# A change to a kernel

A Trainium2 kernel in raw Bass. Each change is traced through the code before it is run; then its result is given, and at the end why.

## The inputs

From the reference program:

~~~python
kernel_name = 'mk_flamingo_gated_d1_seqx_r8_f01f62'
~~~

The reference program's inputs, by name, type and shape:

~~~text
x: float32 [4, 256, 256]
fside_BxS2xS2_0: float32 [4, 256, 256]
ctx_1024: float32 [4, 256, 128]
g_xattn: float32 [1]
g_ffn: float32 [1]
L0_ffn_expert_wealth: float32 [8]
L0_ffn_conf_W: float32 [8, 256]
L0_ffn_conf_b: float32 [8]
L0_ffn_base_gate: float32 [256, 896]
L0_ffn_base_up: float32 [256, 896]
L0_ffn_base_down: float32 [896, 256]
L0_ffn_gate_A: float32 [8, 256, 64]
L0_ffn_gate_B: float32 [8, 64, 896]
L0_ffn_up_A: float32 [8, 256, 64]
L0_ffn_up_B: float32 [8, 64, 896]
L0_ffn_down_A: float32 [8, 896, 64]
L0_ffn_down_B: float32 [8, 64, 256]
~~~

## The kernel

This version passes the check below. Parts that the changes do not touch are left out, as marked.

~~~python
from contextlib import ExitStack
import concourse.bass as bass
from concourse import mybir
ALU = mybir.AluOpType
ACT = mybir.ActivationFunctionType
F32 = mybir.dt.float32
F32R = mybir.dt.float32r
I32 = mybir.dt.int32
U32 = mybir.dt.uint32
BF16 = mybir.dt.bfloat16
AX_X = mybir.AxisListType.X
P = 128
# ... lines 13 to 18 left out
def pair_tiles(pairs, groups):
    return (pairs + groups * (P - 1)) // P
def products_of(m):
    def split_product(outs, hi, lo, whi, wlo, first, last):
        n = len(outs)
        for i in range(n):
            m.matmul(outs[i], hi, whi[i], start=first, stop=False, skip_group_check=True)
        for i in range(n):
            m.matmul(outs[i], hi, wlo[i], start=False, stop=False, skip_group_check=True)
        for i in range(n):
            ins = m.matmul(outs[i], lo, whi[i], start=False, stop=last, skip_group_check=True)
# ... lines 30 to 36 stand in the diff
    I = base_gate.shape[1]
    ER = E * R
    SCALING = 16.0 / 64.0
    TB = S // P
    NT = NB * TB
    HC, EC, IC = H // P, ER // P, I // P
    IH = I // 2
    K = 2
    NG = K * NT
    PAIRS = NG * P
    G = E // GE
    GR = GE * R
    PT = pair_tiles(PAIRS, G)
    assert yg.shape[0] == PAIRS + PT * P and GR == P and NG * P == 2 * NB * S
    assert PT % 2 == 1
    assert TB == 2 and HC == 2 and I2 == P and ER == 512 and IH <= 512 and fside.shape[1] == S
    stack = ExitStack()
    with stack:
        def sem(name):
            return stack.enter_context(nc.semaphore(name))
        def sb(name, shape, dt=F32, scope=stack):
            return scope.enter_context(nc.sbuf_tensor(name, shape, dt))
        def ps(name, shape, dt=F32, scope=stack):
            return scope.enter_context(nc.psum_tensor(name, shape, dt))
        xs_all = sb("x_resid", [P, NT, H])
        ident = sb("ident", [P, P])
        identb = sb("identb", [P, P], BF16)
        WB_hi = sb("WB_hi", [P, 2, G, I], F32R)
        WB_lo = sb("WB_lo", [P, 2, G, I], F32R)
        WA_hi = sb("WA_hi", [P, HC, 2, G, GR], F32R)
        WA_lo = sb("WA_lo", [P, HC, 2, G, GR], F32R)
        WdA_hi = sb("WdA_hi", [P, IC, G, GR], F32R)
        WdA_lo = sb("WdA_lo", [P, IC, G, GR], F32R)
# ... lines 70 to 76 stand in the diff
        mask = sb("mask", [P, PT, GE])
        share = sb("share", [P, K, NT])
        warm = sb("warm", [P, 1])
        gates = sb("gates", [P, 2])
        base_scope = ExitStack()
        Wbase_hi = sb("Wbase_hi", [P, 2, HC, I], F32R, base_scope)
        Wbase_lo = sb("Wbase_lo", [P, 2, HC, I], F32R, base_scope)
        part1 = ExitStack()
        with part1:
            def s1(name, shape, dt=F32):
                return sb(name, shape, dt, part1)
            ones = s1("ones", [P, P])
            bst = s1("bst", [P, NT, 6])
            mv = s1("mv", [P, NT, 2])
            rstd = s1("rstd", [P, NT])
# ... lines 92 to 94 left out
            am1 = s1("am1", [P, NB, 4])
# ... lines 96 to 113 left out
            bids = s1("bids", [P, NT, E])
            eq = s1("eq", [P, NT, E])
            pick = s1("pick", [P, K, NT, E])
            pickb = s1("pickb", [P, NG, G], BF16)
            gp = s1("gp", [P, NG, G])
            par = s1("par", [P, NG])
# ... lines 120 to 122 left out
            place = s1("place", [P, NG, G])
            placef = s1("placef", [P, NG])
            ptile = s1("ptile", [P, NG])
            prow = s1("prow", [P, NG])
            csum = s1("csum", [P, 3, 2 * G])
            tiles_g = s1("tiles_g", [P, G])
            start_g = s1("start_g", [P, G])
# ... lines 130 to 142 stand in the diff
            key = s1("key", [P, NT])
            tiebreak = s1("tiebreak", [P, E])
            dif = s1("dif", [P, NT])
            quant = ExitStack()
            with quant:
                q1 = sb("q1", [P, 4, NB, H], F32, quant)
                q2 = sb("q2", [P, NB, 4, I2], F32, quant)
                q1i = sb("q1i", [P, 2, 4, H], BF16, quant)
                q1T = sb("q1T", [P, 2, 2, HC, S], BF16, quant)
                q2i = q1i[:, :, 0:2, :].rearrange("p r i (a q) -> p r (i a) q", a=2)
                q2T = q1T[:, :, :, 0, :]
                hq = sb("hq", [P, 2, TB, S], F32, quant)
                wrow = sb("wrow", [P, 2, S], F32, quant)
                diag = sb("diag", [P, 4, P], F32, quant)
            quant = ExitStack()
            with quant:
                sb("x2_rows", [P, 2, NB, H], F32, quant)
                x2T_hi = sb("x2T_hi", [P, NB, HC, S], F32R, quant)
                x2T_lo = sb("x2T_lo", [P, NB, HC, S], F32R, quant)
# ... lines 162 to 173 stand in the diff
            xa = s2("xa", [P, 2, GE, R])
            xaT_hi = s2("xaT_hi", [P, 2, P], F32R)
            xaT_lo = s2("xaT_lo", [P, 2, P], F32R)
            Wd_hi = s2("Wd_hi", [P, IC, H + GR], F32R)
            Wd_lo = s2("Wd_lo", [P, IC, H + GR], F32R)
            gb = s2("gb", [P, I])
            hbuf = s2("hbuf", [P, I])
            hT_hi = s2("hT_hi", [P, IC, P], F32R)
            hT_lo = s2("hT_lo", [P, IC, P], F32R)
            zb = s2("zb", [P, GE, R])
# ... lines 184 to 196 stand in the diff
        X2 = [A[3], A[4], A[5], A[7]]
        psum = ExitStack()
        with psum:
            Ab = [ps(f"bankb{i}", [P, 1024], BF16, psum) for i in range(8)]
        psum = ExitStack()
        with psum:
            pG = ps("pG", [P, 2, 512], F32, psum)
            pU = ps("pU", [P, 2, 512], F32, psum)
            pT = ps("pT", [P, 2, 512], F32, psum)
            pY = ps("pY", [P, 512], F32, psum)
# ... lines 207 to 210 left out
        d_raw = [sem(f"d_raw{i}") for i in range(RING)]
        s_ident, s_identb, s_ones, s_tiebreak = sem("s_ident"), sem("s_identb"), sem("s_ones"), sem("s_tiebreak")
        s_whi, s_wlo = sem("s_whi"), sem("s_wlo")
        s_stat, s_var, s_std, s_rstd, s_xn = sem("s_stat"), sem("s_var"), sem("s_std"), sem("s_rstd"), sem("s_xn")
# ... lines 215 to 221 stand in the diff
        s_ratio2, s_sq2, s_srs2 = sem("s_ratio2"), sem("s_sq2"), sem("s_srs2")
        s_diag2, s_bc2, s_inv2 = sem("s_diag2"), sem("s_bc2"), sem("s_inv2")
        s_scaled2, s_clip2, s_q2i, s_q2Tp, s_q2T = sem("s_scaled2"), sem("s_clip2"), sem("s_q2i"), sem("s_q2Tp"), sem("s_q2T")
# ... lines 225 to 237 left out
        d_xin, d_y = sem("d_xin"), sem("d_y")
# ... lines 239 to 242 left out
        s_A, s_xac, s_xaT, s_xahi, s_xalo = sem("s_A"), sem("s_xac"), sem("s_xaT"), sem("s_xahi"), sem("s_xalo")
        s_g, s_u, s_silu, s_h = sem("s_g"), sem("s_u"), sem("s_silu"), sem("s_h")
        s_hT, s_hhi, s_hlo = sem("s_hT"), sem("s_hhi"), sem("s_hlo")
# ... lines 246 to 254 stand in the diff
        def add(moves, hi, lo, width):
            chunks.append((moves, hi, lo, width))
        def add_rows(source, hi, lo):
            for i in range(2):
                cols = slice(i * IH, (i + 1) * IH)
                add([(view(len(chunks))[:, 0:IH], source[:, cols])], hi[:, cols], lo[:, cols], IH)
        for gu, w in enumerate((base_gate, base_up)):
            for c in range(HC):
                add_rows(w[c * P:(c + 1) * P, :], Wbase_hi[:, gu, c, :], Wbase_lo[:, gu, c, :])
        for c in range(HC):
            for gu, w in enumerate((gate_A, up_A)):
                add([(view(len(chunks)).rearrange("p (e r) -> p e r", e=E), w[:, c * P:(c + 1) * P, :].rearrange("e h r -> h e r"))],
                    WA_hi[:, c, gu].rearrange("p g r -> p (g r)"), WA_lo[:, c, gu].rearrange("p g r -> p (g r)"), ER)
        CH_A = len(chunks)
        for gu, w in enumerate((gate_B, up_B)):
# ... lines 270 to 272 left out
        for c in range(IC):
            add([(view(len(chunks)).rearrange("p (e r) -> p e r", e=E), down_A[:, c * P:(c + 1) * P, :].rearrange("e i r -> i e r"))],
# ... lines 275 to 280 left out
        for c0 in range(0, IC, 2):
            c1 = min(c0 + 2, IC)
            w = (c1 - c0) * H
            add([(view(len(chunks))[:, 0:w].rearrange("p (c h) -> p c h", h=H),
                  base_down[c0 * P:c1 * P, :].rearrange("(c p) h -> p c h", p=P))],
                Wd_hi[:, c0:c1, 0:H], Wd_lo[:, c0:c1, 0:H], w)
        NCH = len(chunks)
        landed = []
        for n in range(NCH):
            landed.append((landed[n - RING] if n >= RING else 0) + 16 * len(chunks[n][0]))
        PRE = NT - 2
        def results(b, k):
            g0 = (k * NT + TB * b) * P
            return yg[g0:g0 + TB * P, :].rearrange("(t p) h -> p t h", p=P)
        def factors_bank(b, w):
            return A[4] if b == 0 and w == 1 else A[b]
        block = stack.enter_context(nc.Block())
        @block.sync
        def _(sp):
            xv = x.rearrange("b (j p) h -> p (b j) h", p=P)
            for b in range(NB):
                sp.dma_start(xs_all[:, 2 * b:2 * b + 2, :], xv[:, 2 * b:2 * b + 2, :]).then_inc(d_x[b], 16)
            for n, (moves, _, _, _) in enumerate(chunks):
                if n >= RING:
# ... lines 305 to 317 stand in the diff
        def _(pool):
            g = nc.gpsimd
# ... lines 320 to 328 left out
            g.affine_select(out=before[:, :], in_=before[:, :], compare_op=ALU.is_ge, fill=0.0, base=-1,
                            pattern=[[1, P]], channel_multiplier=-1).then_inc(s_before, 1)
# ... lines 331 to 336 stand in the diff
                g.memset(tiebreak[:, e:e + 1], float(E - e)).then_inc(s_tiebreak, 1)
            g.iota(icol[:, :], pattern=[[1, P]], base=0, channel_multiplier=0).then_inc(s_iota, 1)
            g.iota(irow[:, :], pattern=[[1, 1]], base=0, channel_multiplier=1).then_inc(s_iota, 1)
            g.iota(ipad[:, :], pattern=[[P, PT]], base=PAIRS, channel_multiplier=1).then_inc(s_iota, 1)
            def split_lo(n):
                _, hi, lo, width = chunks[n]
                src = raw[:, n % RING, 0:width]
                if n >= CH_1:
                    src = src.rearrange("p (c h) -> p c h", h=H)
                pool.wait_ge(s_whi, n + 1)
                g.tensor_tensor(lo, src, hi, ALU.subtract).then_inc(s_wlo, 1)
            lo_done = [0]
            def lo(count):
                for _ in range(count):
                    split_lo(lo_done[0])
                    lo_done[0] += 1
            def spread(n, factors):
# ... lines 354 to 359 stand in the diff
                    if b >= 1:
                        pool.wait_ge(s_bc, 2 * b - 1 + w)
                    g.tensor_tensor(diag[:, 2 * w:2 * w + 2, :], ident[:, :].unsqueeze(1).to_broadcast([P, HC, P]),
                                    s_rs[:, w, b, :].unsqueeze(2).to_broadcast([P, HC, P]), ALU.mult).then_inc(s_diag, 1)
            lo(4)
            for b in range(NB):
                pool.wait_ge(s_inv1, b + 1)
                if b == 0:
                    pool.wait_ge(s_bc, 2 * NB)
# ... lines 369 to 372 left out
            for b in range(NB):
                pool.wait_ge(s_sg, b + 1)
                g.tensor_tensor(q2[:, b, 0:2, :], hq[:, b % 2, :, 0:I2], hq[:, b % 2, :, I2:2 * I2], ALU.mult).then_inc(s_a, 1)
# ... lines 376 to 392 left out
            def gather(j):
                if j:
                    pool.wait_ge(s_xT, j)
                g.indirect_dma_start(out=xin[:, :], out_offset=None, in_=xn,
                                     in_offset=bass.IndirectOffsetOnAxis(ap=tok[:, j:j + 1], axis=0)).then_inc(d_xin, 16)
            def gather_base(j):
# ... lines 399 to 401 left out
                g.indirect_dma_start(out=bin_[:, j % 2].rearrange("p a i -> p (a i)"), out_offset=None, in_=gun,
                                     in_offset=bass.IndirectOffsetOnAxis(ap=tok[:, j:j + 1], axis=0)).then_inc(d_bin[j % 2], 16)
            def scatter(j):
                pool.wait_ge(s_yc, j + 1)
                g.indirect_dma_start(out=yg, out_offset=bass.IndirectOffsetOnAxis(ap=dest[:, j:j + 1], axis=0),
                                     in_=yb[:, :], in_offset=None).then_inc(d_y, 16)
# ... lines 408 to 412 left out
            for i in range(2):
                pool.wait_ge(d_bn[i], 16 * NT // 2)
            pool.wait_ge(s_direct, 1)
            gather_base(1)
# ... lines 417 to 434 stand in the diff
            wv = fside.rearrange("b (j p) h -> p b j h", p=P)
            cv = ctxw.rearrange("b (j p) h -> p b j h", p=P)
            for b in range(NB):
                a.dma_start(q1[:, 2:4, b, :], wv[:, b]).then_inc(d_w[b], 16)
# ... lines 439 to 441 left out
            a.dma_start(rows[:, 0, :], conf_b.rearrange("(a e) -> a e", a=1).to_broadcast([P, E])).then_inc(d_small, 16)
            a.dma_start(rows[:, 1, :], wealth.rearrange("(a e) -> a e", a=1).to_broadcast([P, E])).then_inc(d_small, 16)
            a.dma_start(gin[:, 0:1], g_xattn.rearrange("(a e) -> a e", a=1).to_broadcast([P, 1])).then_inc(d_small, 16)
            a.dma_start(gin[:, 1:2], g_ffn.rearrange("(a e) -> a e", a=1).to_broadcast([P, 1])).then_inc(d_small, 16)
            def split(count, end=CH_1):
                for _ in range(count):
# ... lines 448 to 450 left out
                    _, hi, _, width = chunks[n]
                    src = raw[:, n % RING, 0:width]
                    if n >= CH_1:
                        src = src.rearrange("p (c h) -> p c h", h=H)
                    act.wait_ge(d_raw[n % RING], landed[n])
# ... lines 456 to 464 left out
            def integers(b, clip, read, made, to, frm):
# ... lines 466 to 468 left out
                a.activation(to, frm, ACT.Identity, bias=rounder[:, 1:2]).then_inc(made, 1)
# ... lines 470 to 476 left out
            for step in range(NB + 2):
                if step < NB:
                    for i in range(4):
                        act.wait_ge(s_inv1, step + 1)
# ... lines 481 to 517 left out
            def x2_hi(b):
                act.wait_ge(s_x2Tp, b + 1)
                a.dma_start(xn[b * S:(b + 1) * S, :].rearrange("(t p) h -> p t h", p=P), q1[:, 0:2, b, :]).then_inc(d_xn, 16)
                a.copy(x2T_hi[:, b].rearrange("p c s -> p (c s)"), X2[b][:, :]).then_inc(s_x2hi, 1)
            act.wait_ge(s_q2i, NB)
            for b in range(NB):
                act.wait_ge(s_var2, b + 1)
                a.activation(rstd2[:, TB * b:TB * (b + 1)], mv2[:, TB * b:TB * (b + 1), 1], ACT.Sqrt).then_inc(s_std2, 1)
# ... lines 526 to 528 left out
            def base_out(t):
                for gu, (made, copied, pp) in enumerate(((s_bg, s_bgc, pG), (s_bu, s_buc, pU))):
# ... lines 531 to 533 left out
                    elif t == 0 and gu == 0:
                        act.wait_ge(s_x1, NB)
                    a.copy(brow[:, t % 2, gu].rearrange("p (a i) -> p a i", a=2), pp[:, :, 0:IH]).then_inc(copied, 1)
                act.wait_ge(s_bgc, t + 1)
                act.wait_ge(s_buc, t + 1)
# ... lines 539 to 544 stand in the diff
            act.wait_ge(s_logit, 1)
            a.activation(bids[:, :, :], bids[:, :, :], ACT.Sigmoid).then_inc(s_sig, 1)
            split(2)
# ... lines 548 to 551 left out
            a.activation(share[:, 0, :], dif[:, :], ACT.Sigmoid).then_inc(s_share, 1)
            a.activation(share[:, 1, :], dif[:, :], ACT.Sigmoid, scale=-1.0).then_inc(s_share, 1)
            for t in range(3, PRE):
                split(3)
                base_out(t)
            split(CH_1)
# ... lines 558 to 563 stand in the diff
                    act.wait_ge(s_A, j)
                if isinstance(j, int) and j == 1:
                    act.wait_ge(s_direct, 1)
                a.copy(xT_hi[:, :, :].rearrange("p c q -> p (c q)"), pX[:, 0:H]).then_inc(s_xhi, 1)
            def xa_hi(j, first=False):
# ... lines 569 to 571 left out
                a.copy(xaT_hi[:, :, :].rearrange("p a q -> p (a q)"), pX[:, H:H + 2 * P]).then_inc(s_xahi, 1)
            def group(j):
                src = gid[0:1, j:j + 1] if isinstance(j, int) else gid[0:1, bass.ds(j, 1)]
                return act.value_load(src, min_val=0, max_val=G - 1)
            def down_A_group(j, i, g):
                if isinstance(j, int) and j == 0:
                    act.wait_ge(s_wlo, CH_DA)
                else:
                    act.wait_ge(s_down, j)
                to, w = ((Wd_hi, WdA_hi), (Wd_lo, WdA_lo))[i]
                a.copy(to[:, :, H:H + GR], w[:, :, bass.ds(g, 1), :].rearrange("p c a r -> p c (a r)")).then_inc(s_Wd, 1)
# ... lines 583 to 591 left out
            def z_hi(j, first=False):
                act.wait_ge(s_zT, j + 1)
                if not first:
                    act.wait_ge(s_y, j)
                a.copy(zT_hi[:, :], pX[:, 0:P]).then_inc(s_zhi, 1)
# ... lines 597 to 609 left out
            for t in range(PRE, NT):
# ... lines 611 to 614 left out
            for i in range(2):
                act.wait_ge(d_bn[i], 16 * NT // 2)
            split(NCH - CH_1, NCH)
# ... lines 618 to 623 left out
            tile(PT - 1, last=True)
            g = group(PT - 1)
            h_hi(PT - 1)
# ... lines 627 to 638 stand in the diff
            chains = [0]
            s_chain = sem("s_chain")
            def link(ins):
                ins.then_inc(s_chain, 1)
                chains[0] += 1
                dve.wait_ge(s_chain, chains[0])
            for t in range(NT):
                dve.wait_ge(d_x[t // TB], 16)
                v.bn_stats(bst[:, t, :], xs_all[:, t, :]).then_inc(s_stat, 1)
            for t in range(NT):
# ... lines 649 to 651 left out
            v.tensor_scalar(mv[:, :, 1], mv[:, :, 1], LN_EPS, None, ALU.add).then_inc(s_var, 1)
            for b in range(NB):
                dve.wait_ge(s_wT, b + 1)
                v.tensor_reduce(amx[:, 1, b, :], A[4 + b][:, :].rearrange("p (c s) -> p c s", c=HC), AX_X, ALU.max,
                                apply_absolute_value=True).then_inc(s_wamax, 1)
# ... lines 657 to 659 left out
            for t in range(NT):
                v.tensor_scalar(q1[:, t % TB, t // TB, :], xs_all[:, t, :], mv[:, t, 0:1], rstd[:, t:t + 1],
                                ALU.subtract, ALU.mult).then_inc(s_xn, 1)
            for b in range(NB):
                dve.wait_ge(s_xT1, b + 1)
                v.tensor_reduce(amx[:, 0, b, :], A[b][:, :].rearrange("p (c s) -> p c s", c=HC), AX_X, ALU.max,
                                apply_absolute_value=True).then_inc(s_xamax, 1)
# ... lines 667 to 672 left out
            v.tensor_tensor(tmp8[:, :, :], amx[:, 0], tmp8[:, :, :], ALU.mult).then_inc(s_ratio, 1)
            for b in range(NB):
                dve.wait_ge(s_cT, b // 2 + 1)
                v.tensor_reduce(amx2[:, 1, b:b + 1], A[6 + b // 2][:, (b % 2) * S:(b % 2 + 1) * S], AX_X, ALU.max,
                                apply_absolute_value=True).then_inc(s_camax, 1)
# ... lines 678 to 682 left out
            def smooth(b):
                dve.wait_ge(s_xn, NT)
                dve.wait_ge(d_w[b], 16)
# ... lines 686 to 695 stand in the diff
                v.tensor_scalar(sc, am, 1.0 / QMAX, None, ALU.mult)
                link(v.reciprocal(inv, am))
                v.tensor_scalar(inv, inv, QMAX, None, ALU.mult).then_inc(s_inv, 1)
            def clip1(b):
                dve.wait_ge(s_scaled, 4 * b + 4)
                qf = q1[:, :, b, :]
# ... lines 702 to 707 left out
            def deq1(b):
# ... lines 709 to 712 left out
                for j in range(TB):
                    ins = v.scalar_tensor_tensor(out=hq[:, b % 2, j, :], in0=A[4 + b % 2][:, j * S:(j + 1) * S],
                                                 scalar=sc1[:, b, j:j + 1], in1=wrow[:, b % 2, :], op0=ALU.mult, op1=ALU.mult)
# ... lines 716 to 732 left out
            v.tensor_tensor(tmp4[:, :], amx2[:, 0], tmp4[:, :], ALU.mult).then_inc(s_ratio2, 1)
# ... lines 734 to 736 left out
            def smooth2(b):
# ... lines 738 to 745 left out
                v.tensor_scalar(sc2g[:, b, :], sc2[:, b, 0:2], gates[:, 0:1], None, ALU.mult).then_inc(s_sc2g, 1)
# ... lines 747 to 752 left out
            def x1_norm(b):
# ... lines 754 to 756 left out
                for t in range(TB * b, TB * (b + 1)):
                    v.tensor_scalar(q1[:, t % TB, t // TB, :], xs_all[:, t, :], mv2[:, t, 0:1], rstd2[:, t:t + 1],
                                    ALU.subtract, ALU.mult).then_inc(s_x2, 1)
            def x2_lo(b):
                dve.wait_ge(s_x2hi, b + 1)
                v.tensor_tensor(x2T_lo[:, b].rearrange("p c s -> p (c s)"), X2[b][:, :],
                                x2T_hi[:, b].rearrange("p c s -> p (c s)"), ALU.subtract).then_inc(s_x2lo, 1)
            def x1_rows(b):
# ... lines 765 to 772 left out
                xv_ = xs_all[:, 2 * b:2 * b + 2, :]
                v.tensor_tensor(xv_, xv_, hq[:, b % 2], ALU.add).then_inc(s_x1, 1)
# ... lines 775 to 782 left out
                v.tensor_scalar(vs, vs, LN_EPS, None, ALU.add).then_inc(s_var2, 1)
            for step in range(NB + 5):
# ... lines 785 to 792 left out
                if step == 5:
# ... lines 794 to 796 left out
                    v.tensor_tensor(cWT_lo[:, :, :], pc, cWT_hi[:, :, :], ALU.subtract).then_inc(s_cWT, 1)
# ... lines 798 to 805 left out
            v.tensor_tensor(bids[:, :, :], A[4][:, 0:NT * E].rearrange("p (t e) -> p t e", t=NT), row(0), ALU.add).then_inc(s_logit, 1)
# ... lines 807 to 810 left out
            for k in range(K):
# ... lines 812 to 819 left out
                else:
                    v.tensor_tensor(dif[:, :], best[:, 0, :], best[:, 1, :], ALU.subtract).then_inc(s_dif, 1)
# ... lines 822 to 847 left out
            v.tensor_tensor(atrow[:, :, :], prow[:, :].unsqueeze(2).to_broadcast([P, NG, P]),
                            fcol[:, :].unsqueeze(1).to_broadcast([P, NG, P]), ALU.is_equal).then_inc(s_atrow, 1)
            link(v.tensor_tensor(attile[:, :, :], ptile[:, :].unsqueeze(2).to_broadcast([P, NG, PT]),
                                 fcol[:, 0:PT].unsqueeze(1).to_broadcast([P, NG, PT]), ALU.is_equal))
            v.tensor_tensor(attrib[:, :, 0, :], attile[:, :, :], fcol[:, 0:NG].unsqueeze(2).to_broadcast([P, NG, PT]), ALU.mult)
            v.tensor_scalar(attrib[:, :, 1, :], attile[:, :, :], frow[:, :], None, ALU.mult)
            v.tensor_tensor(attrib[:, :, 2, :], attile[:, :, :], par[:, :].unsqueeze(2).to_broadcast([P, NG, PT]), ALU.mult)
            v.tensor_copy(attrib[:, :, 3, :], attile[:, :, :]).then_inc(s_attrib, 1)
            link(v.tensor_tensor(past[:, :, :], fcol[0:1, 0:PT].unsqueeze(2).to_broadcast([1, PT, G]),
                                 ends[0:1].unsqueeze(1).to_broadcast([1, PT, G]), ALU.is_ge))
            link(v.tensor_reduce(gidf[:, :], past[:, :, :], AX_X, ALU.add))
            link(v.tensor_scalar(gidf[:, :], gidf[:, :], float(G - 1), None, ALU.min))
# ... lines 860 to 862 left out
            v.tensor_scalar(mask[:, :, 1], sorted_[:, 2, :], SCALING, None, ALU.mult)
            v.tensor_scalar(mask[:, :, 0], sorted_[:, 2, :], -SCALING, SCALING, ALU.mult, ALU.add)
            link(v.scalar_tensor_tensor(out=destf[:, :], in0=sorted_[:, 0, :], scalar=float(P), in1=sorted_[:, 1, :],
                                        op0=ALU.mult, op1=ALU.add))
            link(v.tensor_tensor(sorted_[:, 3, :], sorted_[:, 3, :], fpad[:, :], ALU.mult))
            link(v.tensor_tensor(destf[:, :], destf[:, :], fpad[:, :], ALU.add))
            link(v.tensor_tensor(destf[:, :], destf[:, :], sorted_[:, 3, :], ALU.subtract))
            link(v.tensor_copy(dest[:, :], destf[:, :]))
# ... lines 871 to 876 stand in the diff
            def x_lo(j):
                dve.wait_ge(s_xhi, j + 1)
                v.tensor_tensor(xT_lo[:, :, :].rearrange("p c q -> p (c q)"), pX[:, 0:H],
                                xT_hi[:, :, :].rearrange("p c q -> p (c q)"), ALU.subtract).then_inc(s_xlo, 1)
            def mask_of(j, a):
                m_ = mask[:, j, :] if isinstance(j, int) else mask[:, bass.ds(j, 1), :].rearrange("p a e -> p (a e)")
                if a == 1:
                    return m_.unsqueeze(2).to_broadcast([P, GE, R])
                return m_.unsqueeze(1).unsqueeze(3).to_broadcast([P, a, GE, R])
            def xa_mask(j, first=False):
# ... lines 887 to 889 left out
                v.tensor_tensor(xa[:, :, :, :], pX[:, H:2 * H].rearrange("p (a e r) -> p a e r", a=2, e=GE), mask_of(j, 2),
                                ALU.mult).then_inc(s_xac, 1)
            def z_mask(j, first=False):
                dve.wait_ge(s_down, j + 1)
                if not first:
                    dve.wait_ge(s_zT, j)
                v.tensor_tensor(zb[:, :, :], pY[:, H:H + GR].rearrange("p (e r) -> p e r", e=GE), mask_of(j, 1),
                                ALU.mult).then_inc(s_zc, 1)
            def xa_lo(j):
                dve.wait_ge(s_xahi, j + 1)
                v.tensor_tensor(xaT_lo[:, :, :].rearrange("p a q -> p (a q)"), pX[:, H:H + 2 * P],
                                xaT_hi[:, :, :].rearrange("p a q -> p (a q)"), ALU.subtract).then_inc(s_xalo, 1)
            def halves(ap):
                return ap.rearrange("p (a i) -> p a i", a=2)
            def g_add(j, slot, first=False):
                dve.wait_ge(s_g, j + 1)
                if first:
                    v.tensor_copy(halves(gb[:, :]), pG[:, :, 0:IH]).then_inc(s_gadd, 1)
# ... lines 908 to 910 left out
                v.tensor_tensor(halves(gb[:, :]), pG[:, :, 0:IH], halves(bin_[:, slot, 0, :]), ALU.add).then_inc(s_gadd, 1)
            def u_add(j, slot, first=False):
                dve.wait_ge(s_u, j + 1)
                if first:
                    v.tensor_copy(halves(hbuf[:, :]), pU[:, :, 0:IH]).then_inc(s_uadd, 1)
                    return
                dve.wait_ge(s_hT, j)
                v.tensor_tensor(halves(hbuf[:, :]), pU[:, :, 0:IH], halves(bin_[:, slot, 1, :]), ALU.add).then_inc(s_uadd, 1)
            def h_mul(j):
                dve.wait_ge(s_silu, j + 1)
                dve.wait_ge(s_uadd, j + 1)
                v.tensor_tensor(hbuf[:, :], hbuf[:, :], gb[:, :], ALU.mult).then_inc(s_h, 1)
            def h_lo(j):
                dve.wait_ge(s_hhi, j + 1)
                v.tensor_tensor(hT_lo[:, :, :].rearrange("p c q -> p (c q)"),
                                pT[:, :, :].rearrange("p a q -> p (a q)")[:, 0:I],
                                hT_hi[:, :, :].rearrange("p c q -> p (c q)"), ALU.subtract).then_inc(s_hlo, 1)
            def z_lo(j):
                dve.wait_ge(s_zhi, j + 1)
                v.tensor_tensor(zT_lo[:, :], pX[:, 0:P], zT_hi[:, :], ALU.subtract).then_inc(s_zlo, 1)
            def y_copy(j, first=False):
                dve.wait_ge(s_y, j + 1)
                if not first:
                    dve.wait_ge(d_y, 16 * j)
                v.tensor_copy(yb[:, :], pY[:, 0:H]).then_inc(s_yc, 1)
            def tile(j, slot, back2=True, back3=True, last=False):
# ... lines 937 to 949 left out
                z_mask(j - 1, not back2)
# ... lines 951 to 954 left out
            for i in range(2):
                dve.wait_ge(d_bn[i], 16 * NT // 2)
# ... lines 957 to 963 left out
            tile(3, 1)
            with dve.Fori(4, PT - 2, 2) as j:
# ... lines 966 to 989 stand in the diff
            pe.wait_ge(s_ident, 1)
            pe.wait_ge(s_identb, 1)
            pe.wait_ge(s_ones, 1)
            for b in range(NB):
                pe.wait_ge(d_w[b], 16)
                for c in range(HC):
                    for j in range(TB):
                        ins = m.transpose(A[4 + b][:, c * S + j * P:c * S + (j + 1) * P], q1[:, 2 + j, b, c * P:(c + 1) * P], ident[:, :])
                ins.then_inc(s_wT, 1)
            for b in range(NB):
                pe.wait_ge(s_xn, TB * (b + 1))
                for c in range(HC):
                    for j in range(TB):
                        ins = m.transpose(A[b][:, c * S + j * P:c * S + (j + 1) * P], q1[:, j, b, c * P:(c + 1) * P], ident[:, :])
                ins.then_inc(s_xT1, 1)
            for b in range(NB):
                pe.wait_ge(d_c, 16 * NB)
                pe.wait_ge(s_wamax, NB)
                for j in range(TB):
# ... lines 1009 to 1012 left out
            for b in range(NB):
                for w in range(2):
                    pe.wait_ge(s_diag, 2 * b + w + 1)
                    m.matmul(factors_bank(b, w)[:, w * H:(w + 1) * H], ones[:, :], diag[:, 2 * w:2 * w + 2, :].rearrange("p a q -> p (a q)"),
                             start=True, stop=True).then_inc(s_bc, 1)
# ... lines 1018 to 1091 left out
            def x2_T(b):
# ... lines 1093 to 1096 left out
                pe.wait_ge(s_x2, TB * (b + 1))
# ... lines 1098 to 1106 left out
            def base(t):
                b, q = t // TB, slice((t % TB) * P, (t % TB + 1) * P)
                for gu, (made, copied) in enumerate(((s_bg, s_bgc), (s_bu, s_buc))):
                    if t >= 1:
                        pe.wait_ge(copied, t)
                    for c in range(HC):
                        if t == 0:
                            pe.wait_ge(s_wlo, 2 * (gu * HC + c + 1))
# ... lines 1115 to 1173 left out
            def expand_B(j, gu, halves_, e, first=False):
                if halves_[0] == 0:
                    if gu == 0:
                        pe.wait_ge(s_xalo, j + 1)
                    if first:
                        pe.wait_ge(s_wlo, CH_B)
                    else:
                        pe.wait_ge((s_gadd, s_uadd)[gu], j)
                pp = (pG, pU)[gu]
                for i in halves_:
                    wsl = [w[:, gu, bass.ds(e, 1), i * IH:(i + 1) * IH].rearrange("p a w -> p (a w)") for w in (WB_hi, WB_lo)]
# ... lines 1185 to 1194 left out
            def down_products(j, chunks_, first=False):
                if chunks_[0] == 0:
                    pe.wait_ge(s_hlo, j + 1)
# ... lines 1198 to 1203 stand in the diff
                for c in chunks_:
                    ins = split_product([pY[:, 0:H + GR]], hT_hi[:, c, :], hT_lo[:, c, :],
                                        [Wd_hi[:, c, :]], [Wd_lo[:, c, :]], c == 0, c == IC - 1)
                if c == IC - 1:
                    ins.then_inc(s_down, 1)
            def z_T(j):
                pe.wait_ge(s_zc, j + 1)
                m.transpose(pX[:, 0:P], zb[:, :, :].rearrange("p e r -> p (e r)"), ident[:, :]).then_inc(s_zT, 1)
            def down_B_products(j, e):
                pe.wait_ge(s_zlo, j + 1)
                wsl = [w[:, bass.ds(e, 1), :].rearrange("p a w -> p (a w)") for w in (WdB_hi, WdB_lo)]
                split_product([pY[:, 0:H]], zT_hi[:, :], zT_lo[:, :], [wsl[0]], [wsl[1]], False, True).then_inc(s_y, 1)
# ... lines 1216 to 1237 left out
            pe.wait_ge(s_wlo, CH_A)
# ... lines 1239 to 1241 left out
            for gu, copied in enumerate((s_bgc, s_buc)):
                pe.wait_ge(copied, NT)
# ... lines 1244 to 1257 left out
            with pe.Fori(4, PT - 2, 2) as j:
                tile(j)
                tile(j + 1)
# ... lines 1261 to 1269 stand in the diff
def kernel(**inputs):
    import numpy as _np
    import concourse.bacc as _bacc
# ... lines 1273 to 1276 left out
    for name in _INS:
        a = _np.ascontiguousarray(inputs[name])
        arrays[f"in_{name}_dram"] = a
        args.append(nc.dram_tensor(f"in_{name}_dram", a.shape, _mybir.dt.from_np(a.dtype), kind="ExternalInput").ap())
    shape = inputs['x'].shape
# ... lines 1282 to 1288 stand in the diff
    r = _run(nc, [arrays], core_ids=[0])
    return r.results[0]["out_0_dram"]
~~~

## The check

Each version is built for the chip and then run in the instruction-level simulator with its race detector on. The run must end, and the outputs must be finite and agree with the reference within bounds. A version can fail by a data race, a semaphore race, a deadlock, NaN or inf, wrong values, a read of memory that it has not written, or a refusal by the build. The simulator fills memory that was never written with NaN and refuses most reads of bytes that still belong to an earlier tile. The race detector takes semaphore waits and drains, with what follows from them, as order. Queue order serves between TensorE's matmuls and transposes, except in the row-tile case below; on another engine it does not order a compute instruction's write after an earlier compute instruction's read, whatever the distance. It also counts as data races, when nothing orders them, two engines on one PSUM bank and 32-partition quadrant, reads included; two matmuls from different row tiles of one tiling mode into one bank and quadrant; and two Pool instructions in which different Q7 cores both read or both write the same 16 partitions, the cores being counted from each operand's start partition. A wait on an engine's compute instruction covers its earlier compute instructions. Most reads of SBUF or PSUM bytes last written under another tensor's name are refused, padding included.

## Change 1, to the kernel above

~~~diff
--- before.py
+++ after.py
@@ -30,7 +30,7 @@
         return ins
     return split_product
 def build(nc, x, fside, ctxw, g_xattn, g_ffn, wealth, conf_W, conf_b,
-          base_gate, base_up, base_down, gate_A, gate_B, up_A, up_B, down_A, down_B, xn, gun, yg, out):
+          base_gate, base_up, base_down, gate_A, gate_B, up_A, up_B, down_A, down_B, xn, gun, yg, shares, out):
     NB, S, H = x.shape
     I2 = ctxw.shape[2]
     E, _, R = gate_A.shape
@@ -70,7 +70,19 @@
         WdB_hi = sb("WdB_hi", [P, G, H], F32R)
         WdB_lo = sb("WdB_lo", [P, G, H], F32R)
         RING, RW = 4, 512
+        DIRECT = 2
+        onehot_scope = ExitStack()
+        with onehot_scope:
+            onehot = sb("onehot", [P, DIRECT, NT, P], F32R, onehot_scope)
         raw = sb("raw", [P, RING, RW])
+        fcol = sb("fcol", [P, P])
+        destf = sb("destf", [P, PT])
+        over = sb("over", [P, DIRECT])
+        tokf = sb("tokf", [P, DIRECT])
+        offs = sb("offs", [P, NT])
+        tokrel = sb("tokrel", [P, DIRECT, NT])
+        pairrow = sb("pairrow", [P, DIRECT], I32)
+        shp = sb("shp", [P, DIRECT])
         gid = sb("gid", [1, PT], I32)
         dest = sb("dest", [P, PT], I32)
         tok = sb("tok", [P, PT], I32)
@@ -130,13 +142,11 @@
             icol = s1("icol", [P, P], I32)
             irow = s1("irow", [P, 1], I32)
             ipad = s1("ipad", [P, PT], I32)
-            fcol = s1("fcol", [P, P])
             frow = s1("frow", [P, 1])
             fpad = s1("fpad", [P, PT])
             attile = s1("attile", [P, NG, PT])
             attrib = s1("attrib", [P, NG, 4, PT], BF16)
             sorted_ = s1("sorted", [P, 4, PT])
-            destf = s1("destf", [P, PT])
             past = s1("past", [1, PT, G])
             gidf = s1("gidf", [1, PT])
             best = s1("best", [P, 2, NT])
@@ -162,12 +172,16 @@
                 brow = sb("brow", [P, 2, 2, I], F32, quant)
                 early = ExitStack()
                 with early:
+                    none = sb("none", [P, H], F32, early)
+                early = ExitStack()
+                with early:
                     confT = sb("confT", [E, NB, S], F32, early)
                 atrow = sb("atrow", [P, NG, P], BF16, quant)
         part2 = ExitStack()
         with part2:
             def s2(name, shape, dt=F32):
                 return sb(name, shape, dt, part2)
+            s2("gap", [P, 2, H])
             xin = s2("xin", [P, H])
             xT_hi = s2("xT_hi", [P, HC, P], F32R)
             xT_lo = s2("xT_lo", [P, HC, P], F32R)
@@ -184,13 +198,13 @@
             zT_hi = s2("zT_hi", [P, P], F32R)
             zT_lo = s2("zT_lo", [P, P], F32R)
             yb = s2("yb", [P, H])
+            yhi = s2("yhi", [P, DIRECT, H], F32R)
+            ylo = s2("ylo", [P, DIRECT, H], F32R)
         base_scope.close()
         bin_scope = ExitStack()
         with bin_scope:
             bin_ = sb("bin", [P, 2, 2, I], F32, bin_scope)
-        part3 = ExitStack()
-        with part3:
-            yr = sb("yr", [P, K, NT, H], F32, part3)
+            yr = sb("yr", [P, K, NT, H], F32, bin_scope)
         psum = ExitStack()
         with psum:
             A = [ps(f"bank{i}", [P, 512], F32, psum) for i in range(8)]
@@ -215,7 +229,7 @@
         s_wT, s_xT1, s_cT, s_aT = sem("s_wT"), sem("s_xT1"), sem("s_cT"), sem("s_aT")
         s_wamax, s_xamax, s_camax = sem("s_wamax"), sem("s_xamax"), sem("s_camax")
         s_ratio, s_sq, s_srs = sem("s_ratio"), sem("s_sq"), sem("s_srs")
-        s_diag, s_bc, s_smooth, s_am1, s_inv1 = sem("s_diag"), sem("s_bc"), sem("s_smooth"), sem("s_am1"), sem("s_inv1")
+        s_diag, s_bc, s_inv1 = sem("s_diag"), sem("s_bc"), sem("s_inv1")
         s_scaled, s_clip, s_q1i, s_q1Tp, s_q1T = sem("s_scaled"), sem("s_clip"), sem("s_q1i"), sem("s_q1Tp"), sem("s_q1T")
         s_diagw, s_wbc, s_wrow, s_mm1, s_deq1 = sem("s_diagw"), sem("s_wbc"), sem("s_wrow"), sem("s_mm1"), sem("s_deq1")
         s_sg, s_a = sem("s_sg"), sem("s_a")
@@ -246,9 +260,12 @@
         s_Wd = sem("s_Wd")
         s_down, s_zc, s_zT, s_zhi, s_zlo, s_y, s_yc = (sem("s_down"), sem("s_zc"), sem("s_zT"), sem("s_zhi"), sem("s_zlo"),
                                                        sem("s_y"), sem("s_yc"))
-        d_rows = [[sem(f"d_rows{b}_{k}") for k in range(K)] for b in range(NB)]
-        s_out1, s_second, d_out = sem("s_out1"), sem("s_second"), sem("d_out")
-        s_sum = [sem(f"s_sum{b}") for b in range(NB)]
+        d_rows = [sem(f"d_rows{b}") for b in range(NB)]
+        s_out1, s_second, s_both, d_out = sem("s_out1"), sem("s_second"), sem("s_both"), sem("d_out")
+        s_none, d_none, d_shares, d_shp = sem("s_none"), sem("d_none"), sem("d_shares"), sem("d_shp")
+        s_pairrow, s_onehot, s_yhi, s_ylo, s_patch = (sem("s_pairrow"), sem("s_onehot"), sem("s_yhi"),
+                                                                 sem("s_ylo"), sem("s_patch"))
+        s_sum = sem("s_sum")
         chunks = []
         def view(n):
             return raw[:, n % RING, :]
@@ -305,13 +322,17 @@
                     sp.wait_ge(s_wlo, n - RING + 1)
                 for dst, src in moves:
                     sp.dma_start(dst, src).then_inc(d_raw[n % RING], 16)
-            sp.wait_ge(d_y, 16 * PT)
+                if n == RING:
+                    sp.wait_ge(s_none, 1)
+                    sp.dma_start(yg[0:PAIRS, :].rearrange("(g p) h -> p g h", p=P),
+                                 none[:, :].unsqueeze(1).to_broadcast([P, NG, H])).then_inc(d_none, 16)
+            sp.wait_ge(d_y, 16 * (PT - DIRECT))
             for b in range(NB):
                 for k in range(K):
-                    sp.dma_start(yr[:, k, TB * b:TB * (b + 1), :], results(b, k)).then_inc(d_rows[b][k], 16)
+                    sp.dma_start(yr[:, k, TB * b:TB * (b + 1), :], results(b, k)).then_inc(d_rows[b], 16)
             ov = out.rearrange("b (j p) h -> b p j h", p=P)
             for b in range(NB):
-                sp.wait_ge(s_sum[b], 1)
+                sp.wait_ge(s_sum, b + 1)
                 sp.dma_start(ov[b], xs_all[:, TB * b:TB * (b + 1), :]).then_inc(d_out, 16)
             sp.wait_ge(d_out, 16 * NB)
         @block.gpsimd
@@ -331,6 +352,7 @@
             pool.wait_ge(s_before, 1)
             g.tensor_copy(beforeb[:, :], before[:, :]).then_inc(s_before, 1)
             g.memset(onesb[:, :], 1.0).then_inc(s_onesb, 1)
+            g.memset(none[:, :], 0.0).then_inc(s_none, 1)
             for i, value in enumerate((ROUND, -ROUND)):
                 g.memset(rounder[:, i:i + 1], value).then_inc(s_rounder, 1)
             for e in range(E):
@@ -354,6 +376,7 @@
                 return (diag[:, 0:n, :], ident[:, :].unsqueeze(1).to_broadcast([P, n, P]), factors.unsqueeze(2).to_broadcast([P, n, P]),
                         ALU.mult)
             lo(4)
+            pool.wait_ge(d_none, 16)
             pool.wait_ge(s_srs, 4)
             for b in range(NB):
                 for w in range(2):
@@ -417,18 +440,25 @@
             gather_base(2)
             for n in range(CH_1, NCH):
                 split_lo(n)
-            for j in range(1, PT + 3):
+            pool.wait_ge(s_pairrow, 1)
+            pool.wait_ge(d_shares, 16)
+            for i in range(DIRECT):
+                g.indirect_dma_start(out=shp[:, i:i + 1], out_offset=None, in_=shares,
+                                     in_offset=bass.IndirectOffsetOnAxis(ap=pairrow[:, i:i + 1], axis=0)).then_inc(d_shp, 16)
+            pool.wait_ge(d_none, 16)
+            for j in range(1, PT):
                 if 2 <= j < PT:
                     gather(j)
                 if 3 <= j < PT:
                     gather_base(j)
                 if j >= 3:
                     scatter(j - 3)
-            for b in range(0, NB, 2):
+            scatter(PT - DIRECT - 1)
+            for b in range(NB):
                 pool.wait_ge(s_out1, TB * (b + 1))
-                pool.wait_ge(s_second, b // 2 + 1)
+                pool.wait_ge(s_second, b + 1)
                 bt = slice(TB * b, TB * (b + 1))
-                g.tensor_tensor(xs_all[:, bt, :], xs_all[:, bt, :], yr[:, 1, bt, :], ALU.add).then_inc(s_sum[b], 1)
+                g.tensor_tensor(xs_all[:, bt, :], xs_all[:, bt, :], yr[:, 1, bt, :], ALU.add).then_inc(s_both, 1)
         @block.scalar
         def _(act):
             a = nc.scalar
@@ -539,6 +569,7 @@
                 a.dma_start(gun[t * P:(t + 1) * P, :], brow[:, t % 2].rearrange("p a i -> p (a i)")).then_inc(d_bn[t % 2], 16)
             x2_hi(NB - 1)
             base_out(0)
+            act.wait_ge(d_none, 16)
             for b in range(NB):
                 act.wait_ge(s_confT, b + 1)
                 a.copy(confT[:, b, :], A[6 - b % 2][0:E, 0:S]).then_inc(s_confTc, 1)
@@ -558,6 +589,8 @@
             act.wait_ge(s_plan, 1)
             act.wait_ge(d_xn, 16 * NB)
             act.wait_ge(s_share, 3)
+            with nc.allow_non_contiguous_dma(reason="one share per pair, 2048 in all"):
+                a.dma_start(shares.rearrange("(g p) one -> p (g one)", p=P), share[:, :, :].rearrange("p k t -> p (k t)")).then_inc(d_shares, 16)
             def x_hi(j):
                 act.wait_ge(s_xT, j + 1)
                 if not (isinstance(j, int) and j == 0):
@@ -627,12 +660,20 @@
             z_hi(PT - 2)
             down_A_group(PT - 1, 0, g)
             down_A_group(PT - 1, 1, g)
-            z_hi(PT - 1)
-            for b in range(0, NB, 2):
-                act.wait_ge(d_rows[b][1], 16)
+            def y_hi(i):
+                act.wait_ge(s_y, PT - DIRECT + i + 1)
+                a.activation(yhi[:, i, :], pY[:, 0:H], ACT.Copy, scale=shp[:, i:i + 1]).then_inc(s_yhi, 1)
+            act.wait_ge(d_shp, 16 * DIRECT)
+            y_hi(0)
+            def second_choice(b):
+                act.wait_ge(d_rows[b], 16 * K)
                 for t in range(TB * b, TB * (b + 1)):
                     ins = a.activation(yr[:, 1, t, :], yr[:, 1, t, :], ACT.Copy, scale=share[:, 1, t:t + 1])
                 ins.then_inc(s_second, 1)
+            for b in range(NB):
+                second_choice(b)
+            z_hi(PT - 1)
+            y_hi(1)
         @block.vector
         def _(dve):
             v = nc.vector
@@ -686,10 +727,10 @@
                 for w in range(2):
                     dve.wait_ge(s_bc, 2 * b + 1 + w if b == 0 else 2 * b + 2)
                     qv = q1[:, 2 * w:2 * w + 2, b, :]
-                    v.tensor_tensor(qv, qv, factors_bank(b, w)[:, w * H:(w + 1) * H].unsqueeze(1).to_broadcast([P, 2, H]), ALU.mult).then_inc(s_smooth, 1)
-                dve.wait_ge(s_smooth, 2 * b + 2)
-                v.tensor_reduce(am1[:, b, :], q1[:, :, b, :], AX_X, ALU.max, apply_absolute_value=True).then_inc(s_am1, 1)
-                dve.wait_ge(s_am1, b + 1)
+                    ins = v.tensor_tensor(qv, qv, factors_bank(b, w)[:, w * H:(w + 1) * H].unsqueeze(1).to_broadcast([P, 2, H]), ALU.mult)
+                    if w == 1:
+                        link(ins)
+                link(v.tensor_reduce(am1[:, b, :], q1[:, :, b, :], AX_X, ALU.max, apply_absolute_value=True))
                 scales(am1[:, b, :], inv1[:, b, :], sc1[:, b, :], s_inv1, b)
             def scales(am, inv, sc, s_inv, b):
                 link(v.tensor_scalar(am, am, EPS, None, ALU.max))
@@ -871,6 +912,12 @@
             v.tensor_scalar(tok[:, :], dest[:, :], NT * P - 1, None, ALU.bitwise_and).then_inc(s_plan, 1)
             dve.wait_ge(s_share, 2)
             v.tensor_scalar(share[:, :, :], share[:, :, :], gates[:, 1:2], None, ALU.mult).then_inc(s_share, 1)
+            v.tensor_scalar(pairrow[:, :], dest[:, PT - DIRECT:PT], PAIRS - 1, None, ALU.bitwise_and).then_inc(s_pairrow, 1)
+            link(v.tensor_scalar(over[:, :], destf[:, PT - DIRECT:PT], float(NT * P), float(-NT * P), ALU.is_ge, ALU.mult))
+            link(v.tensor_tensor(tokf[:, :], over[:, :], destf[:, PT - DIRECT:PT], ALU.add))
+            link(v.tensor_scalar(offs[:, :], fcol[:, 0:NT], float(P), None, ALU.mult))
+            link(v.tensor_tensor(tokrel[:, :, :], tokf[:, :].unsqueeze(2).to_broadcast([P, DIRECT, NT]),
+                                 offs[:, :].unsqueeze(1).to_broadcast([P, DIRECT, NT]), ALU.subtract))
             dve.wait_ge(s_plan, 1)
             dve.wait_ge(s_share, 3)
             dve.wait_ge(d_xn, 16 * NB)
@@ -966,24 +1013,36 @@
                 tile(j, 0)
                 tile(j + 1, 1)
             tile(PT - 1, (PT - 1) % 2, last=True)
+            def choose(i):
+                v.tensor_tensor(onehot[:, i], fcol[:, :].unsqueeze(1).to_broadcast([P, NT, P]),
+                                tokrel[:, i, :].unsqueeze(2).to_broadcast([P, NT, P]), ALU.is_equal).then_inc(s_onehot, 1)
+            def y_lo(i):
+                dve.wait_ge(s_yhi, i + 1)
+                v.scalar_tensor_tensor(out=ylo[:, i, :], in0=pY[:, 0:H], scalar=shp[:, i:i + 1], in1=yhi[:, i, :],
+                                       op0=ALU.mult, op1=ALU.subtract).then_inc(s_ylo, 1)
+            dve.wait_ge(d_shp, 16 * DIRECT)
+            dve.wait_ge(s_wlo, NCH)
             z_lo(PT - 2)
+            choose(0)
             h_lo(PT - 1)
-            y_copy(PT - 2)
-            z_mask(PT - 1)
-            z_lo(PT - 1)
-            y_copy(PT - 1)
-            for b in range(NB):
-                dve.wait_ge(d_rows[b][0], 16)
+            y_lo(0)
+            choose(1)
+            def first_choice(b):
+                dve.wait_ge(d_rows[b], 16 * K)
                 for t in range(TB * b, TB * (b + 1)):
                     v.scalar_tensor_tensor(out=xs_all[:, t, :], in0=yr[:, 0, t, :], scalar=share[:, 0, t:t + 1],
                                            in1=xs_all[:, t, :], op0=ALU.mult, op1=ALU.add).then_inc(s_out1, 1)
-                if b % 2:
-                    dve.wait_ge(d_rows[b][1], 16)
-                    for t in range(TB * b, TB * (b + 1)):
-                        dve.wait_ge(s_out1, t + 1)
-                        ins = v.scalar_tensor_tensor(out=xs_all[:, t, :], in0=yr[:, 1, t, :], scalar=share[:, 1, t:t + 1],
-                                                     in1=xs_all[:, t, :], op0=ALU.mult, op1=ALU.add)
-                    ins.then_inc(s_sum[b], 1)
+            for b in range(NB):
+                first_choice(b)
+            z_mask(PT - 1)
+            z_lo(PT - 1)
+            y_lo(1)
+            patches = (pG[:, 0, :], pG[:, 1, :], pU[:, 0, :], pU[:, 1, :])
+            for b in range(NB):
+                dve.wait_ge(s_both, b + 1)
+                dve.wait_ge(s_patch, b + 1)
+                xv_ = xs_all[:, TB * b:TB * (b + 1), :]
+                v.tensor_tensor(xv_, xv_, patches[b].rearrange("p (t h) -> p t h", t=TB), ALU.add).then_inc(s_sum, 1)
         @block.tensor
         def _(pe):
             m = nc.tensor
@@ -1198,6 +1257,9 @@
                     pe.wait_ge(s_Wd, 2 * (j + 1))
                     if first:
                         pe.wait_ge(s_wlo, NCH)
+                    elif isinstance(j, int) and j == PT - 1:
+                        pe.wait_ge(s_ylo, 1)
+                        pe.wait_ge(s_zc, j)
                     else:
                         pe.wait_ge(s_yc, j)
                         pe.wait_ge(s_zc, j)
@@ -1261,9 +1323,21 @@
             tile(PT - 1, last=True)
             z_T(PT - 2)
             down_B_products(PT - 2, group(PT - 2))
+            patches = (pG[:, 0, :], pG[:, 1, :], pU[:, 0, :], pU[:, 1, :])
+            def patch(i):
+                pe.wait_ge(s_onehot, i + 1)
+                pe.wait_ge(s_ylo, i + 1)
+                for t in range(NT):
+                    to = patches[t // TB][:, (t % TB) * H:(t % TB + 1) * H]
+                    m.matmul(to, onehot[:, i, t, :], yhi[:, i, :], start=(i == 0 and t % TB == 0), stop=False, skip_group_check=True)
+                    ins = m.matmul(to, onehot[:, i, t, :], ylo[:, i, :], start=False, stop=(i == DIRECT - 1), skip_group_check=True)
+                    if i == DIRECT - 1 and t % TB == TB - 1:
+                        ins.then_inc(s_patch, 1)
+            patch(0)
             down_products(PT - 1, range(IC))
             z_T(PT - 1)
             down_B_products(PT - 1, group(PT - 1))
+            patch(1)
 _INS = ['x', 'fside_BxS2xS2_0', 'ctx_1024', 'g_xattn', 'g_ffn', 'L0_ffn_expert_wealth', 'L0_ffn_conf_W', 'L0_ffn_conf_b',
         'L0_ffn_base_gate', 'L0_ffn_base_up', 'L0_ffn_base_down', 'L0_ffn_gate_A', 'L0_ffn_gate_B', 'L0_ffn_up_A',
         'L0_ffn_up_B', 'L0_ffn_down_A', 'L0_ffn_down_B']
@@ -1282,7 +1356,7 @@
     tokens, pairs = shape[0] * shape[1], 2 * shape[0] * shape[1]
     tiles = pair_tiles(pairs, inputs['L0_ffn_gate_A'].shape[0] // GE)
     for name, rows, cols in (("normed", tokens, shape[2]), ("base_products", tokens, 2 * inputs['L0_ffn_base_gate'].shape[1]),
-                             ("results", pairs + 128 * tiles, shape[2])):
+                             ("results", pairs + 128 * tiles, shape[2]), ("shares", pairs, 1)):
         args.append(nc.dram_tensor(name, [rows, cols], _mybir.dt.float32, kind="Internal").ap())
     args.append(nc.dram_tensor("out_0_dram", shape, _mybir.dt.from_np(_np.dtype('float32')), kind="ExternalOutput").ap())
     build(nc, *args)
~~~

### Trace

**Step 1. The diff by hunk.**
- `build` takes `shares`, and a DRAM tensor [pairs, 1] is added.
- `onehot` gets its own scope under `raw`. `fcol` and `destf` leave part1, and `over, tokf, offs, tokrel, pairrow, shp` are new.
- `none` sits under `confT`. `gap` leads part2, `yhi`/`ylo` end it, and `yr` follows `bin_`.
- Semaphores: `s_smooth, s_am1` go; `d_rows` has one per b; `s_sum` is single; ten are new.
- SP: a zero DMA into `yg`, then `d_y` wait 16*(PT-2).
- Pool: memset of `none`, wait `d_none`, share gathers, two scatters fewer, every b added on Pool.
- ACT: share store, `y_hi`, `second_choice`.
- DVE: `link` in `smooth`, index arithmetic, `choose`, `y_lo`, `first_choice`, patch adds.
- PE: a special wait in `down_products`, and `patch`.

**Step 2. Constants.** TB=2 and HC=2 give S=H=256. `patches` has four entries, and 2048 pairs give NT=8, NB=4, NG=16. ER=512 and GR=128 with mask columns 0 and 1 give GE=2, R=64, E=8, G=4. PT=(2048+508)//128=19. I is `base_gate.shape[1]`, 896. The size of `gap` (2048) fits I=896: `Wbase` is 2*14336, and `bin_`+`yr` = 14336+16384 = 28672+2048. The `min(c0+2, IC)` for odd IC=7 agrees.

**Step 3. Does `onehot` hit live `raw`?** `onehot` is 2*8*128*4=8192 bytes and `raw` is 4*512*4=8192, the same bytes. DVE has `dve.wait_ge(s_wlo, NCH)` before `choose(0)`. Pool's last read of `raw` makes that increment, and Pool waited on `s_whi`, which covers ACT's reads and the DMA landing. Each half is written whole before PE reads it.

**Step 4. Does `none` hit live data?** First quant scope: 16384+8192+4096+4096+4096+2048=38912, where `diag` starts. Second: 3*8192+14336=38912, so `none` covers half of `diag`. Pool writes `diag` only after `pool.wait_ge(d_none, 16)`. ACT waits `d_none` before `confT`; `atrow` comes after the router work that follows. Could that wait deadlock? SP issues the zero DMA at n=4 after `s_wlo>=1` and `s_none>=1`. Pool has done the memset and `lo(4)` by then. It does not.

**Step 5. Does `yr` overlap anything live?** It spans `Wbase_lo` and exactly `gap`, given I=896. `Wbase_lo` and the first part1 bytes are last read long before `d_y` reaches 272. That value rests on scatter 16, hence y of tile 16, behind all base products. Were I=768, `yr` would reach `xin` and `xT_hi`; the offsets of step 4 make 896 the consistent value.

**Step 6. Space.** Persistent: xs_all 8192, identities 768, WB 57344, WA 16384, WdA 28672, WdB 8192, raw 8192, fcol 512 come to 128256. Small ones padded to 32 add 896, giving 129152. With `Wbase`, 157824. Part2: gap 2048, xin to xaT_lo 7168, Wd 21504, gb+hbuf 7168, hT 7168, zb 512, zT 1024, yb 1024, yhi+ylo 4096, total 51712. Sum 209536 against about 208 KiB: about 3456 free. The part1 path cannot be summed because of omitted lines; it grows by only about 224 bytes.

**Step 7. Shifted part2 over part1.** After the plan DVE reads `fcol` and `destf`, now persistent. Could early part2 writes strike `brow` while its DMA runs? ACT, DVE and Pool each wait `d_bn` to the full count, but part of DVE's first tile is left out. This cannot be settled from printed lines.

**Step 8. Index arithmetic.** A pair row is (k*8+t)*128+p. For destf=1500, over=-1024 and tokf=476; tokrel for t=3 is 92, so column 92 of block 3 is 1. A pad has destf>=2048, tokf>=1024, tokrel>=128 even at t=7: no column matches. `pairrow` = dest & 2047 stays in range. The store `"(g p) one -> p (g one)"` uses the same order. Each dependent DVE result is linked, and `dest` was linked before.

**Step 9. Shares.** ACT stores after `s_share>=3`; Pool gathers after `d_shares` 16 and `s_pairrow`. ACT and DVE both wait `d_shp` 32, the full count of both DMAs.

**Step 10. Scatters.** Loop j=1..18: scatter(0) at j=3, scatter(15) at j=18, then scatter(16). That is 17, and SP waits 16*17. Rows of tiles 17 and 18 keep the zeros, since no scatter writes them; Pool waited `d_none` before scattering the other tiles. `s_yc` needs 17 for the last: y_copy(0..16), the last in tile 18's omitted body, as the old tail began at y_copy(17).

**Step 11. pY.** y_hi(0) waits `s_y>=18`, tile 17's result. y_lo(0) waits `s_yhi>=1`, so ACT and DVE do not read the bank together. down_products(18) waits `s_ylo>=1` and `s_zc>=18`, covering both reads. z_mask(18) reads after `s_down` 19; y_hi(1) waits `s_y` 19; y_lo(1) waits `s_yhi` 2. Closed by those waits.

**Step 12. patch(0) into pG and pU.** `s_onehot>=1` follows DVE's g_add and u_add of tile 18. At t=0 start clears the bank's bits; t=1 without start finds its columns clear and overwrites, as the skill's PSUM page describes. The low product adds. At t=2 a new bank starts. patch(1) has no start, and nothing between writes those banks. N is 256 columns, M 128. Operands are F32R, written as such by ACT and DVE.

**Step 13. Does the tail block?** DVE does y_lo(0), choose(1), then first_choice needs `d_rows` 32, from SP after scatter 16, already free. ACT does y_hi(0), second_choice, z_hi(18). PE does patch(0), down 18, then z_T(18) waits `s_zc` 19, from DVE after first_choice. Nothing there waits on PE's later work, so no cycle forms.

**Step 14. Final sums.** Pool waits `s_out1` 2(b+1) and `s_second` b+1, then gives `s_both`. DVE adds bank b after `s_both` and `s_patch` b+1; PE may still be writing the next bank, a different one. SP waits `s_sum` b+1, incremented in DVE order. One PSUM input per add is legal.

**Step 15. `smooth`.** The w=1 multiply is linked, which covers w=0, and the reduce is linked before `scales`. Omitted lines cannot be checked for uses of the removed semaphores.

**Step 16. Forecast.** No fault was found. The riskiest new access is `onehot` over `raw`, closed by `dve.wait_ge(s_wlo, NCH)`; next is `none` over `diag`, closed by `pool.wait_ge(d_none, 16)`. What remains open in omitted lines includes the part1 space, the shifted overlap and uses of the removed semaphores. A pass is expected.

Verdict before the run: it passes the check (chance of passing: 80 in 100).

### Result

The version passed the check.

## Why change 1 passed

A near version failed with a data race:

~~~text
RaceCondition: Single-core race (core 0)
WRITE(diag) without proper synchronization with prior op READ(none) that updates d_none to 16, but this WRITE only waited on d_none >= 0. The prior op is SDMA packets on HWDGE queue of SP (qSPDynamicHW) engines 0,1,2,3,4,5,6,7,8,9,10,11,12,13,14,15 (#9 on engine 0).
Prior Instruction I-63 :  SP DMACopy wait:S[s_none]>=1 out=[dt.float32@results_set:[[256, 128], [32768, 16], [1, 256]]] in=[dt.float32@none_set:[[256, 128], [0, 16], [1, 256]]] queue=qSPDynamicHW mode=Copy oob_is_err=True cce_op=AluOpType.bypass single_packet=False ant_dge_precooked=True  update:S[d_none]+=16
[cut]
~~~

From that version to this one:

~~~diff
--- before.py
+++ after.py
@@ -377,4 +377,5 @@
                         ALU.mult)
             lo(4)
+            pool.wait_ge(d_none, 16)
             pool.wait_ge(s_srs, 4)
             for b in range(NB):
~~~

The risky place is the zero fill of `yg`. SP's copy reads `none`, which shares the first 1024 of the 2048 bytes of `diag`: both start 38912 bytes into their `quant` scope. Pool first writes `diag` early, after its first `lo(4)` and the wait on `s_srs`. Nothing else printed there waits for SP's copy: `lo(4)` rests on `s_whi`, and `s_srs` comes from the smoothing work.

`pool.wait_ge(d_none, 16)` before the first `diag` write holds Pool until the copy's full count of 16, which the Trainium skill's DMA page gives as the sign that all data landed. The wait cannot block: SP needs only `s_none` 1 and `s_wlo` 1, both given by the end of `lo(4)`.

The near version lacks exactly that line. Its message names the pair: a write of `diag` against the read of `none`, the write having "only waited on d_none >= 0". Pool's later wait before the scatters protects `yg`, not the source bytes. The rule, a compute instruction's write must be ordered after the completion of an earlier DMA read of those bytes, comes from the message and agrees with the DMA page. On a chip, `diag` values could reach `yg`, whose rows for the two directly patched tiles no scatter replaces; not run.

The trace in hindsight. The forecast was right. Step 4 decided it, with both byte totals and the wait on Pool. Step 6 is false in "xin to xaT_lo 7168": `xin` 1024, `xT` 2048, `xa` 1024 and `xaT` 2048 make 6144. Part2 is then 50688, not 51712; the sum 208512, not 209536; and about 4,300 bytes are free, not 3456. The conclusion stands.

The pass settles, for the checker, step 6's part1 space, step 7's shifted overlap and step 15's removed semaphores. Those rested on left-out lines, as did part of step 4 (`atrow`) and step 10 (the omitted tile body).

To carry over. When a change lays a DMA's source buffer over a later buffer through scopes, add up the offsets and check that every writer of the later buffer is ordered after that DMA's read, as by a wait for its full completion count; a wait placed later for its destination does not cover the source.
